# A change to a kernel

A Trainium2 kernel in raw Bass. Each change is traced through the code before it is run; then its result is given, and at the end why.

## The inputs

From the reference program:

~~~python
kernel_name = 'mk_conv_attn_hybrid_d2_conv_nhwc768_r4_42ea50'
~~~

The reference program's inputs, by name, type and shape:

~~~text
x: float32 [8, 16, 16, 192]
L0_conv_n1_w: float32 [192]
L0_conv_n1_b: float32 [192]
L0_conv_qkv_w: float32 [192, 576]
L0_conv_qkv_b: float32 [576]
L0_conv_proj_w: float32 [192, 192]
L0_conv_proj_b: float32 [192]
L0_conv_rel_pos_h: float32 [27, 16]
L0_conv_rel_pos_w: float32 [27, 16]
L0_conv_n2_w: float32 [192]
L0_conv_n2_b: float32 [192]
L0_conv_lin1_w: float32 [192, 768]
L0_conv_lin1_b: float32 [768]
L0_conv_lin2_w: float32 [768, 192]
L0_conv_lin2_b: float32 [192]
L1_attn_W_qkv: float32 [192, 576]
L1_attn_b_qkv: float32 [576]
L1_attn_W_out: float32 [192, 192]
L1_attn_b_out: float32 [192]
L1_ffn_phi: float32 [4, 256, 192]
L1_ffn_w1: float32 [4, 192, 768]
L1_ffn_b1: float32 [4, 768]
L1_ffn_w2: float32 [4, 768, 192]
L1_ffn_b2: float32 [4, 192]
~~~

## The kernel

This version passes the check below. Parts that the changes do not touch are left out, as marked.

~~~python
from contextlib import ExitStack
import concourse.bass as bass
from concourse import mybir
P = 128
F32 = mybir.dt.float32
F32R = mybir.dt.float32r
BF16 = mybir.dt.bfloat16
ALU = mybir.AluOpType
ACT = mybir.ActivationFunctionType
AX = mybir.AxisListType
B, H, W, D = 8, 16, 16, 192
T = H * W
TT = T // P
PAIRS = B // 2
NT = 2 * TT
N = NT * P
R1 = D - P
MLP = 4 * D
MC = MLP // P
WS, NH, HD = 14, 12, 16
G, HG = 3, 4
HP = NH // 2
HALF = WS // 2
QT = HALF * WS
# ... lines 25 to 34 left out
REL_BANKS = (2, 4, 5, 1), (7, 3, 6, 0)
AH, AD = 3, 64
NE, NS = 4, 256
ST = NE * NS // P
# ... lines 39 to 42 left out
CPHI = CA + 3 * D
CW1 = CPHI + NE * NS
WALL = CW1 + NE * MLP
CHUNK = 256
N1, CQB, CKB, N2, L1B = (2 * G + n for n in (0, 4, 6, 8, 12))
E1B = L1B + MC
NCHUNK = WALL // CHUNK
QKV_CHUNKS = -(-CL1 // CHUNK)
QKV = QKV_CHUNKS * CHUNK
A_CHUNKS = CW1 // CHUNK
# ... lines 53 to 55 left out
def build(nc, x, xe, wall0, wall1, rel, wp, w2a, w2e, bias_cols, bias_rows, b2r, c_ident, c_keys,
          c_border, c_mask, out):
    with ExitStack() as ctx:
        def sb(name, shape, dt=F32):
            return ctx.enter_context(nc.sbuf_tensor(name, shape, dt))
        def sem(name):
            return ctx.enter_context(nc.semaphore(name))
        xres = sb("xres", [P, B * TT, D])
        ws = sb("ws", [P, 4, CW1], F32R)
        with nc.sbuf_tensor("room", [P, 4 * (WALL - CW1)], F32) as room:
            pass
        wx = sb("wx", [P, 4, WALL - CW1], F32R)
        xs = sb("xs", [P, 3, N + P + 4 * QT], F32R)
        ident = sb("ident", [P, P])
# ... lines 70 to 76 stand in the diff
        mhalf = sb("mhalf", [P, NT + 1])
        xn = sb("xn", [P, NT + 1, 256])
        xt = sb("xt", [P, 2, N + P])
        nm = sb("nm", [P, 2, HG])
# ... lines 81 to 87 stand in the diff
            for shape in spec:
                size = 1
                for n in shape:
                    size *= n
                v = area[:, at:at + size]
                if len(shape) == 2:
                    v = v.rearrange("p (a b) -> p a b", b=shape[1])
                elif len(shape) == 3:
                    v = v.rearrange("p (a b c) -> p a b c", b=shape[1], c=shape[2])
                elif len(shape) == 4:
                    v = v.rearrange("p (a b c d) -> p a b c d", b=shape[1], c=shape[2], d=shape[3])
                got.append(v)
                at += size
            assert at <= AREA, at
            return got
        (qs, qb, ka, kae, pp, pt, xedge) = views([
            (2 * HP, T), (2 * HP, EREAL), (HP, 2, T), (HP, 2, EKEYS), (3, 2 * UH, EKEYS), (2, 2, 512), (D,)])
        ve = room[:, 0:NT * HP * VB].rearrange("p (t a c) -> p t a c", a=HP, c=VB)
        vee = room[:, NT * HP * VB:(NT + 3) * HP * VB].rearrange("p (t a c) -> p t a c", a=HP, c=VB)
        den = room[:, (NT + 3) * HP * VB:(NT + 3) * HP * VB + 2 * N].rearrange("p (u n) -> p u n", u=2)
        at = (NT + 3) * HP * VB + 2 * N
# ... lines 109 to 112 left out
        first = pp.rearrange("p a b c -> p (a b c)")[:, 0:2 * QKV].rearrange("p (k c) -> p k c", k=2)
        kc, kec = pt[:, 0, 1, 0:T], pt[:, 1, 0, 0:EKEYS]
        qraw = pp.rearrange("p a b c -> p (a b c)")[:, 0:G * N].rearrange("p (g n) -> p g n", g=G)
        (hT, w2l) = views([(MC, N), (MC, D)])
        CAT = MC * N + MC * D
        (_, cqk, cq2, cv, _, cp, cpt, co) = views([
            (CAT,), (2, 2, N), (2, 2, N), (2 * NT, AH, AD + 1), (376,), (2, 3 * P), (2, 3 * P), (NT, D)])
# ... lines 120 to 129 stand in the diff
        best = bc
        nrm, rrs = sb("nrm", [P, NT]), sb("rrs", [P, NT])
# ... lines 132 to 139 stand in the diff
            sem(n) for n in ("w_split", "q_hi", "q_lo"))
        ln_mv, ln_rstd, ln_xn, ln_tr, ln_tr_e, ln_xt, ln_xt_e, ln_hi, ln_split = (
            sem(n) for n in ("ln_mv", "ln_rstd", "ln_xn", "ln_tr", "ln_tr_e", "ln_xt", "ln_xt_e", "ln_hi", "ln_split"))
        a_q, a_k, a_v, a_qraw, a_ka, a_kb, a_ve, a_kae, a_rel, a_qa = (
            sem(n) for n in ("a_q", "a_k", "a_v", "a_qraw", "a_ka", "a_kb", "a_ve", "a_kae", "a_rel", "a_qa"))
        a_qw, a_qb, a_xw, a_hi = (
            sem(n) for n in ("a_qw", "a_qb", "a_xw", "a_hi"))
        a_s, a_nm, a_p, a_t, a_pta, a_o, a_own, a_on = (
            sem(n) for n in ("a_s", "a_nm", "a_p", "a_t", "a_pta", "a_o", "a_own", "a_on"))
        o_tr, o_td, o_ta, o_proj, o_res = (
            sem(n) for n in ("o_tr", "o_td", "o_ta", "o_proj", "o_res"))
        b_h, b_gelu, b_y, b_res, b_bias, ld_b = (
            sem(n) for n in ("b_h", "b_gelu", "b_y", "b_res", "b_bias", "ld_b"))
        c_qk, c_v, c_qt, c_ve, c_s, c_nm, c_p, c_t, c_pt, c_o = (
            sem(n) for n in ("c_qk", "c_v", "c_qt", "c_ve", "c_s", "c_nm", "c_p", "c_t", "c_pt", "c_o"))
        c_own, c_on = (
            sem(n) for n in ("c_own", "c_on"))
        d_l, d_ra, d_rt, d_pm, d_nm, d_bt, d_bc, d_cs, d_ce = (
            sem(n) for n in ("d_l", "d_ra", "d_rt", "d_pm", "d_nm", "d_bt", "d_bc", "d_cs", "d_ce"))
        d_ncm, d_dt, d_rc, d_own, d_dn, d_dtr, d_de, d_da = (
# ... lines 160 to 165 stand in the diff
            c0, c1 = wcols
            w_ = ws[:, :, c0:c1] if c0 < CW1 else wx[:, :, c0 - CW1:c1 - CW1]
            pairs = [(w_[:, 0], x0), (w_[:, 1], x0), (w_[:, 0], x1), (w_[:, 2], x2), (w_[:, 3], x2)]
            for n, (wp_, xp_) in enumerate(pairs):
                l, r = (xp_, wp_) if weights_moving else (wp_, xp_)
                last = mm(out_, l, r, start=n == 0, stop=n == len(pairs) - 1)
            return last
        def xcols(a, b):
            return [xs[:, k, a:b] for k in range(3)]
        def scols(a, b):
            return [s[:, a:b] for s in slots]
# ... lines 177 to 186 left out
        from_one = dict(pe=(a_v, a_s, b_y, d_st, d_o, d_y, o_proj), dve=(o_res, b_res, a_on, d_res, d_ye, d_ss),
                        act=(b_gelu, d_gelu, a_pta))
        def start_counts(eng, name):
            for s_ in from_one[name]:
                eng.sem_inc(s_, 1)
# ... lines 192 to 197 left out
        gate = [sem(f"gate_{n}") for n in ("pe", "dve", "pool")]
        def gated(eng, n):
            eng.sem_inc(gate[n], 1)
        def position_terms(copy, cols, q):
# ... lines 202 to 204 left out
            for r in range(HG):
                rows = slice(64 * (r % 2) + 32 * cols, 64 * (r % 2) + 32 * cols + 32)
                to = qs[rows, r // 2 * 2 * G:(r // 2 + 1) * 2 * G].rearrange("p a (y x) -> p a y x", x=W)
                to = to[:, :, :, 4 * q:4 * q + 4] if cols else to[:, :, 4 * q:4 * q + 4, :]
                last = copy(to, got[32 * r:32 * r + 32])
# ... lines 210 to 212 left out
        def _(sp):
            sp.dma_start(xres[:, 0:NT, :], x[0:N].rearrange("(t p) d -> p t d", p=P)).then_inc(ld_x, 16)
            sp.dma_start(xedge, xe[0]).then_inc(ld_x, 16)
            for k, wall in enumerate((wall0, wall1)):
                sp.dma_start(first[:, k], wall[:, 0:QKV]).then_inc(ld_q, 16)
            for dst, src in ((ident[:], c_ident), (bcol[:], bias_cols), (brow[:], bias_rows[:, 0:2, :]), (kc, c_keys),
                             (kec, c_border), (pt[:, 0, 0, 0:P], c_mask)):
                sp.dma_start(dst, src).then_inc(ld_c, 16)
            sp.wait_ge(setup_pool, 3)
            for r in range(HG):
                q = slice(32 * r, 32 * r + 32)
                sp.dma_start(relt[q, :, q], rel[q]).then_inc(ld_p, 16)
            sp.dma_start(xres[:, NT:, :], x[N:].rearrange("(t p) d -> p t d", p=P)).then_inc(ld_r, 16)
            sp.dma_start(wproj[:], wp).then_inc(ld_r, 16)
            for n in range(1, PAIRS):
                sp.wait_ge(ln_xn, n)
                sp.dma_start(xedge, xe[n]).then_inc(ld_e, 16)
            sp.wait_ge(o_res, 1 + 2 * PAIRS)
# ... lines 231 to 239 stand in the diff
            sp.wait_ge(stored, 16 * PAIRS)
        @block.gpsimd
        def _(pool):
            nc.gpsimd.memset(mhalf[:], -0.5).then_inc(setup_pool, 1)
            pool.wait_ge(setup_pool, 1)
            nc.gpsimd.memset(ot1[R1:P, :], 1.0).then_inc(setup_pool, 1)
            pool.wait_ge(setup_pool, 2)
            nc.gpsimd.memset(relt.rearrange("p a b -> p (a b)"), 0.0).then_inc(setup_pool, 1)
            pool.wait_ge(setup_pool, 3)
            def norm_scale(f, tiles, k):
                pool.wait_ge(ln_mv, f + 1)
                gated(pool, 2)
                nc.gpsimd.tensor_scalar(rstd[:, 0:tiles], mv[:, 0:tiles, 1], EPS, 1.0, ALU.add, ALU.mult)\
# ... lines 253 to 256 left out
            def split_chunk(c, k, experts=False, final=False):
                pool.wait_ge(ld_w, (c - QKV_CHUNKS) * 32 + 32)
                gated(pool, 2)
                to, cols = ws, bass.ds(c * CHUNK, CHUNK)
                if experts:
                    to, cols = wx, bass.ds(c * CHUNK - CW1, CHUNK)
                nc.gpsimd.tensor_copy(to[:, 0, cols], stage[:, 0, :]).then_inc(pool_own, 1)
                nc.gpsimd.tensor_copy(to[:, 2, cols], stage[:, 1, :]).then_inc(pool_own, 1)
# ... lines 265 to 270 left out
                pool.sem_inc(w_split, 1)
# ... lines 272 to 274 left out
                pool.dma_start(stage[:, 0, :], wall0[:, cols2]).then_inc(ld_w, 16)
                pool.dma_start(stage[:, 1, :], wall1[:, cols2]).then_inc(ld_w, 16)
            norm_scale(0, NT + 1, 1)
            pool.dma_start(stage[:, 0, :], wall0[:, QKV:QKV + CHUNK]).then_inc(ld_w, 16)
            pool.dma_start(stage[:, 1, :], wall1[:, QKV:QKV + CHUNK]).then_inc(ld_w, 16)
# ... lines 280 to 283 left out
            def body(it, nxt, chunks):
# ... lines 285 to 302 left out
                nc.gpsimd.tensor_copy(kef[:, :, EREAL // 2:EREAL], kf[:, :, WS * W:T]).then_inc(a_kae, 1)
                pool.wait_ge(a_qa, it * 4 + 4)
                pool.wait_ge(a_qw, it * 4 + 4)
                gated(pool, 2)
                nc.gpsimd.tensor_copy(qb[:, :, 0:EREAL // 2].rearrange("p a (y x) -> p a y x", x=EW),
                                      qs.rearrange("p a (y x) -> p a y x", x=W)[:, :, :, WS:W]).then_inc(a_qb, 1)
                nc.gpsimd.tensor_copy(qb[:, :, EREAL // 2:EREAL], qs[:, :, WS * W:T]).then_inc(a_qb, 1)
                if nxt:
                    norm_scale(it + 1, NT + 1, base + 1)
                for c in range(chunks):
                    split_chunk(it * per + QKV_CHUNKS + c, base + nxt + 4 * c)
# ... lines 314 to 317 left out
            chunk = A_CHUNKS
            def dispatch_combine(n):
                for s in range(ST):
                    pool.wait_ge(d_rc, n * ST + s + 1)
                    nc.gpsimd.tensor_tensor(dt_[:, s % 4], dt_[:, s % 4],
                                            rcs[:, 2 * s:2 * s + 2].unsqueeze(2).broadcast_to([P, 2, T]), ALU.mult)\
                        .then_inc(d_dn, 1)
# ... lines 325 to 330 stand in the diff
                        dispatch_combine(n - 1)
                    k1 += 1
                    norm_scale(4 * ph + n, NT, k1)
                    upto = min(NCHUNK, A_CHUNKS + max(0, 4 * ph + n - 4) + 2 * max(0, 4 * ph + n - 8))
                    if ph == 1 and n == 1:
                        pool.wait_ge(o_res, 1 + 2 * PAIRS)
                    while chunk < upto:
# ... lines 338 to 348 stand in the diff
                front_stats(f, n, tiles)
                front_scale(f, n, tiles, range(tiles), used)
            def front_stats(f, n, tiles):
                xt_ = tiles_of(n, tiles)
                if tiles > NT:
                    dve.wait_ge(ld_e, 16 * n)
                for j in range(tiles):
                    last = V.bn_stats(st6[:, j, :], xt_[j])
                last.then_inc(dve_own, 1)
                dve.wait_ge(dve_own, f + 1)
                gated(dve, 1)
                for j in range(tiles):
                    last = V.bn_aggr(mv[:, j, :], st6[:, j, :])
                last.then_inc(ln_mv, 1)
            def front_scale(f, n, tiles, js, used=()):
                xt_ = tiles_of(n, tiles)
                if js[0] == 0:
                    dve.wait_ge(ln_rstd, f + 1)
                    dve.wait_ge(ln_tr, 2 * f)
                    for s_, v_ in used:
                        dve.wait_ge(s_, v_)
                for j in js:
                    V.tensor_scalar(xn[:, j, 0:D], xt_[j], mv[:, j, 0:1], rstd[:, j:j + 1], ALU.subtract, ALU.mult)
                    last = V.tensor_scalar(xn[:, j, D:256], xt_[j][:, P:D], mv[:, j, 0:1], rstd[:, j:j + 1],
                                           ALU.subtract, ALU.mult)
                if js[-1] == tiles - 1:
                    last.then_inc(ln_xn, 1)
            def front_split(f, tiles, *used, parts=(0, 1, 2)):
                c = tiles * P
                if 0 in parts:
                    dve.wait_ge(ln_xt, 2 * f + 2)
                    if tiles > NT:
                        dve.wait_ge(ln_xt_e, f + 1)
                    for s_, v_ in used:
                        dve.wait_ge(s_, v_)
                    V.tensor_copy(xs[:, 0, 0:c], xt[:, 0, 0:c])
                    V.tensor_copy(xs[:, 2, 0:c], xt[:, 1, 0:c]).then_inc(ln_hi, 1)
# ... lines 386 to 391 left out
            def residual(it, banks, ready, n0, done):
                for b in range(2):
                    dve.wait_ge(ready, 2 * n0 + b + 2)
                    rows = xres[:, bass.ds(it * NT + 2 * b, 2), :]
                    V.tensor_tensor(rows, ps[:, banks[b], 0:2 * D].rearrange("p (t d) -> p t d", d=D), rows,
                                    ALU.add).then_inc(done, 1)
            def heads(v_):
                return v_.rearrange("p a (b c) -> p a b c", c=HD)[:, :, 0:5:4, :]
            dve.wait_ge(ld_x, 32)
            front_norm(0, 0, NT + 1)
            dve.wait_ge(ld_c, 16 * 6)
# ... lines 403 to 419 left out
            def tokens_split(it, nxt, part):
                if part == 0:
                    dve.wait_ge(a_v, 3 * it + 4)
                    dve.wait_ge(ln_xt, 2 * it + 3)
                    V.tensor_copy(xs[:, 0, 0:N], xt[:, 0, 0:N]).then_inc(a_hi, 1)
# ... lines 425 to 427 left out
                if part == 2:
                    dve.wait_ge(ln_xt, 2 * it + 4)
                    V.tensor_copy(xs[:, 2, 0:N], xt[:, 1, 0:N]).then_inc(ln_hi, 1)
# ... lines 431 to 435 left out
                if part == 4 and nxt:
                    dve.wait_ge(ln_xt_e, it + 2)
                    V.tensor_copy(xs[:, 0, N:N + P], xt[:, 0, N:])
                    V.tensor_copy(xs[:, 2, N:N + P], xt[:, 1, N:]).then_inc(a_hi, 1)
# ... lines 440 to 443 left out
            def body_a(it, nxt):
                dve.wait_ge(a_k, it * G + 1)
                for r in range(HG):
                    to = ka[64 * (r % 2):64 * (r % 2) + HD, r // 2 * G].rearrange("p i t -> p (i t)")
# ... lines 448 to 471 left out
                def scaled(d):
                    dve.wait_ge(a_own, it * OUTS + d + 1)
                    for p in range(2):
                        rows, parts, keys, i, h = unit(2 * d + p)
# ... lines 476 to 479 left out
                        to = (ot0 if h < 4 else ot1)[at]
# ... lines 481 to 490 left out
                for u in range(UNITS + 6):
                    if u < UNITS:
                        rows, parts, keys, i, h = unit(u)
# ... lines 494 to 504 left out
                    front = (it + 1, it + 1, NT + 1) if nxt else (PAIRS, 0, NT)
                    if u == 0:
                        if nxt:
                            dve.wait_ge(ld_r, 32)
# ... lines 509 to 517 left out
            def body_b(it, nxt):
# ... lines 519 to 521 left out
                V.tensor_tensor(rows, rows, brow[:, 0, :].unsqueeze(1).broadcast_to([P, NT, D]), ALU.add).then_inc(b_bias, 1)
# ... lines 523 to 528 left out
            def front_low(f, used):
                for s_, v_ in used:
                    dve.wait_ge(s_, v_)
                dve.wait_ge(ln_xt, 2 * f + 1)
                V.tensor_tensor(xs[:, 1, 0:N], ps[:, 7, :], xs[:, 0, 0:N].bitcast(F32), ALU.subtract).then_inc(ln_hi, 1)
                dve.wait_ge(ln_xt, 2 * f + 2)
# ... lines 535 to 549 left out
            def normal(w):
# ... lines 551 to 558 left out
                V.tensor_tensor(co[:, 2 * b:2 * b + 2, AD * h:AD * h + AD], po[:, :, 0:AD],
                                rs[:, w % 2, 0:2].unsqueeze(2).broadcast_to([P, 2, AD]), ALU.mult).then_inc(c_on, 1)
# ... lines 561 to 572 left out
            front_scale(*front_of(1), range(0, NT))
            for w in range(CUNITS):
# ... lines 575 to 577 left out
                if u == 2 and it + 2 <= PAIRS:
                    front_stats(*front_of(it + 2))
                if u >= 4 and it + 1 < PAIRS:
                    values_out(it + 1, u - 4, 6)
                if u >= 4 and it + 2 <= PAIRS:
                    front_scale(*front_of(it + 2), range(2 * u - 8, 2 * u - 6))
                if w:
                    normal(w - 1)
                if u == (1 if it == 0 else 0):
                    front_low(2 * PAIRS + it + 1, [(c_v, 2 * it + 2)])
                if u == 3 and it:
                    image_residual(it - 1, 1)
                if u == 5:
# ... lines 591 to 596 stand in the diff
                        V.tensor_tensor(best, ct[:, 0, :], ct[:, 1, :], ALU.max).then_inc(d_pm, 1)
                    else:
                        dve.wait_ge(d_pm, it * (ST - 1) + s - 1)
                        V.tensor_tensor(best, best, ct[:, s, :], ALU.max).then_inc(d_pm, 1)
                def least(s):
                    dve.wait_ge(d_ra, it * ST + s + 1)
                    V.tensor_reduce(ncm[:, 2 * s:2 * s + 2], ct[:, s, :].rearrange("p (b t) -> p b t", b=2),
                                    AX.X, ALU.max, negate=True).then_inc(d_ncm, 1)
                def inverse(v):
                    dve.wait_ge(d_dt, it * ST + v + 1)
                    V.reciprocal(rcs[:, 2 * v:2 * v + 2], csum[:, 2 * v:2 * v + 2]).then_inc(d_rc, 1)
                def turned_weights(v):
                    dve.wait_ge(d_dtr, it * ST + v + 1)
                    V.tensor_copy(dd[:, :, :, v * P:(v + 1) * P],
# ... lines 611 to 633 left out
                for s in range(3, ST):
# ... lines 635 to 639 left out
                V.tensor_copy(bc, ps[:, 5, :]).then_inc(d_bc, 1)
                for h in range(2):
                    for b in range(2):
                        dve.wait_ge(d_sh, it * 4 + 2 * h + b + 1)
                        bank = slot_bank(b, h)
                        V.tensor_tensor(slot_cols(slots[1], b, h), ps[:, bank, :].rearrange("p (e s) -> p e s", e=2),
                                        slot_cols(slots[0], b, h).bitcast(F32), ALU.subtract)
# ... lines 647 to 662 stand in the diff
                    dve.wait_ge(d_o, 1 + it * 2 + k + 1)
                    po = ps[:, 6 + k, 0:2 * (D + 1)].rearrange("p (t c) -> p t c", c=D + 1)
                    V.reciprocal(rrs[:, 2 * k:2 * k + 2], po[:, :, D]).then_inc(d_own, 1)
                    dve.wait_ge(d_own, it * 2 + k + 1)
                    for t in range(2):
                        xt_ = xres[:, it * NT + 2 * k + t, :]
                        V.scalar_tensor_tensor(xt_, po[:, t, 0:D], rrs[:, 2 * k + t:2 * k + t + 1], xt_,
                                               ALU.mult, ALU.add).then_inc(d_res, 1)
            loop(dve, body_d)
        @block.scalar
        def _(act):
            A = nc.scalar
            start_counts(act, "act")
            def front_turned(f, tiles, affine):
                for k in range(3 if tiles > NT else 2):
                    front_turned_part(f, affine, k)
            def front_turned_part(f, affine, k):
                def norm(k):
                    if not affine:
                        return {}
                    return dict(scale=bcol[:, affine + k:affine + k + 1], bias=bcol[:, affine + 2 + k:affine + 3 + k])
                if k == 0:
                    act.wait_ge(ln_split, f)
                if k < 2:
                    act.wait_ge(ln_tr, 2 * f + k + 1)
                    A.activation(xt[:, k, 0:N], ps[:, 7, :], ACT.Identity, **norm(k)).then_inc(ln_xt, 1)
                else:
                    act.wait_ge(ln_tr_e, f + 1)
                    for k in range(2):
                        last = A.activation(xt[:, k, N:N + P], ps[:, 7, k * P:k * P + P], ACT.Identity, **norm(k))
                    last.then_inc(ln_xt_e, 1)
            act.wait_ge(ld_q, 32)
# ... lines 695 to 697 left out
            act.wait_ge(ld_c, 16 * 6)
# ... lines 699 to 705 left out
            for a in range(HP):
                for r in (0, 1):
                    src = slice(32 * (2 * (a // G) + r), 32 * (2 * (a // G) + r) + HD)
                    last = A.activation(kae[64 * r:64 * r + HD, a, :, EREAL:EKEYS],
                                        kec[src, EREAL:EKEYS].unsqueeze(1).broadcast_to([HD, 2, EPAD]), ACT.Identity,
                                        bias=bcol[src, G + a % G:G + 1 + a % G])
            last.then_inc(setup_act, 1)
            def body_a(it, nxt):
                for g in range(G):
                    act.wait_ge(a_q, it * G + g + 1)
                    A.activation(qraw[:, g, :], ps[:, g, :], ACT.Identity, bias=bcol[:, g:g + 1]).then_inc(a_qraw, 1)
                for g in (1, 2):
                    act.wait_ge(a_k, it * G + g + 1)
                    for r in range(HG):
                        to = ka[64 * (r % 2):64 * (r % 2) + HD, r // 2 * G + g].rearrange("p i t -> p (i t)")
                        last = A.activation(to, ps[32 * r:32 * r + HD, G + g, :], ACT.Identity, scale=HD ** -0.5,
                                            bias=bcol[32 * r:32 * r + HD, G + g:G + g + 1])
                    last.then_inc(a_kb, 1)
                for q in range(4):
                    act.wait_ge(a_rel, it * 4 + q + 1)
                    position_terms(A.copy, 0, q).then_inc(a_qa, 1)
                base = it * UNITS
                for u in range(UNITS + 2):
                    if u >= 2:
                        v = u - 2
                        rows, parts, keys, i, h = unit(v)
# ... lines 732 to 737 left out
                    if u < UNITS:
                        rows, parts, keys, i, h = unit(u)
# ... lines 740 to 752 left out
            def body_b(it, nxt):
                act.wait_ge(b_y, 1 + it * 2)
                for m in range(MC):
                    act.wait_ge(b_h, it * MC + m + 1)
# ... lines 757 to 760 left out
            def keys_out(j, k, bank):
# ... lines 762 to 764 left out
                if k == 0:
                    A.activation(cqk[:, j % 2, 0, :], ps[:, bank, :], ACT.Identity, scale=AD ** -0.5,
                                 bias=bcol[:, CQB:CQB + 1]).then_inc(c_qt, 1)
# ... lines 768 to 770 left out
                else:
                    for b in range(2):
                        rows, cols = slice(AD * b, AD * b + AD), slice(T * b, T * b + T)
                        A.activation(cq2[rows, j % 2, 0, 0:T], ps[0:AD, bank, cols], ACT.Identity, scale=AD ** -0.5,
                                     bias=bcol[0:AD, CQB + 1:CQB + 2])
                        last = A.activation(cq2[rows, j % 2, 1, 0:T], ps[AD:P, bank, cols], ACT.Identity,
                                            bias=bcol[AD:P, CKB + 1:CKB + 2])
# ... lines 778 to 785 left out
            def turned_out(w):
# ... lines 787 to 789 left out
                A.activation(cpt[:, w % 2, :], ps[:, 3 + w % 2, 0:3 * P], ACT.Copy).then_inc(c_pt, 1)
            def front_high(f, k, last_v):
# ... lines 792 to 794 left out
                A.activation(xs[:, 2 * k, 0:N], ps[:, 7 - k, :], ACT.Copy).then_inc(ln_xt, 1)
            def image_out(it, b):
# ... lines 797 to 799 left out
                A.activation(ot0[:, T * b:T * b + T], ps[:, 7, 0:T], ACT.Copy)
                A.activation(ot1[0:R1, T * b:T * b + T], ps[0:R1, 7, T:2 * T], ACT.Copy).then_inc(o_ta, 1)
# ... lines 802 to 804 left out
            for w in range(CUNITS):
# ... lines 806 to 813 left out
                turned_out(w)
                if turn:
                    front_high(2 * PAIRS + it + 1, 1, 2 * it + 2)
                if more and u == 2:
                    keys_out(it + 1, 1, 7)
                if u == 1 and it:
                    image_out(it - 1, 1)
                if u == 4:
                    image_out(it, 0)
            image_out(PAIRS - 1, 1)
            def body_d(it, nxt):
                for s in range(ST + 1):
                    if s < ST:
                        act.wait_ge(d_l, it * ST + s + 1)
                        A.activation(ct[:, s, :], ps[:, logit_bank(s), :], ACT.Copy).then_inc(d_ra, 1)
                    if 1 <= s:
                        v = s - 1
                        act.wait_ge(d_ncm, it * ST + v + 1)
                        if v >= 4:
                            act.wait_ge(d_dtr, it * ST + v - 3)
                        for b in range(2):
                            last = A.activation(dt_[:, v % 4, b, :], ct[:, v, b * T:b * T + T], ACT.Exp,
                                                bias=ncm[:, 2 * v + b:2 * v + b + 1],
                                                accum_out=csum[:, 2 * v + b:2 * v + b + 1])
                        last.then_inc(d_dt, 1)
                for v in range(4, ST):
                    act.wait_ge(d_dtr, it * ST + v + 1)
                    A.activation(dd[:, :, :, v * P:(v + 1) * P],
                                 ps[:, 6 + v % 2, :].rearrange("p (b j c) -> p b j c", b=2, c=P), ACT.Copy)\
                        .then_inc(d_da, 1)
                for h in range(2):
                    for b in range(2):
                        act.wait_ge(d_st, 1 + it * 4 + 2 * h + b + 1)
                        bank = slot_bank(b, h)
                        A.activation(slot_cols(slots[0], b, h), ps[:, bank, :].rearrange("p (e s) -> p e s", e=2), ACT.Copy)
# ... lines 849 to 861 stand in the diff
            loop(act, body_d)
        @block.tensor
# ... lines 864 to 869 stand in the diff
            def front_turn_part(f, k, *free):
                if k == 0:
                    pe.wait_ge(ln_xn, f + 1)
                    for s_, v_ in free:
                        pe.wait_ge(s_, v_)
                pe.wait_ge(ln_xt, 2 * f + k)
                if k < 2:
                    for j in range(NT):
                        last = tr(ps[:, 7, j * P:j * P + P], xn[:, j, k * P:k * P + P], ident[:])
                    last.then_inc(ln_tr, 1)
                else:
                    for k in range(2):
                        last = tr(ps[:, 7, k * P:k * P + P], xn[:, NT, k * P:k * P + P], ident[:])
                    last.then_inc(ln_tr_e, 1)
            pe.wait_ge(ld_c, 16 * 6)
            front_turn(0, NT + 1)
            pe.wait_ge(ld_p, 16 * HG)
# ... lines 887 to 903 left out
            def values(d, n):
                rows, parts, keys, i, h = unit(2 * d)
                at, vc = n * parts * rows, slice(n * 3 * HD, n * 3 * HD + 4 * HD)
                for k in range(2) if parts == 2 else ((2, 0, 1), (0, 1, 2))[n]:
                    for p in range(2):
# ... lines 909 to 914 left out
                        else:
                            part = slice(64 * k, 64 * k + 64)
# ... lines 917 to 919 left out
            def queries(g):
                product(ps[:, g, :], (CQ + g * P, CQ + g * P + P), xcols(0, N)).then_inc(a_q, 1)
            def keys_of(g):
                product(ps[:, 3 + g, :], (CK + g * P, CK + g * P + P), xcols(0, N)).then_inc(a_k, 1)
            def body_a(it, nxt):
# ... lines 925 to 928 left out
                for step in range(4):
# ... lines 930 to 936 left out
                    for k in range(4):
                        at = 4 * step + k
                        for cols in range(2):
                            rows = q4.rearrange("p a (y x) -> p a y x", x=W)
                            to = ps[:, REL_BANKS[cols][step], 0:384]
                            to = to.rearrange("p (a y k) -> p k a y", k=4, a=2 * G)[:, k] if cols else \
# ... lines 943 to 956 left out
                product(ps[:, V_BANKS[2], 0:D], (CV, CV + D), xcols(N, N + P), True).then_inc(a_v, 1)
                base = it * UNITS
                for u in range(UNITS + 4):
                    if u < UNITS:
                        rows, parts, keys, i, h = unit(u)
# ... lines 962 to 971 left out
                    if 2 <= u < UNITS + 2:
                        v = u - 2
                        rows, parts, keys, i, h = unit(v)
# ... lines 975 to 989 left out
                    if u >= 4:
                        d, n = (u - 4) // 2, (u - 4) % 2
                        if n == 0:
# ... lines 993 to 997 left out
                            if d in (1, 3):
                                pe.wait_ge(ln_xt, 2 * it + 3 + d // 2)
# ... lines 1000 to 1030 left out
            pe.wait_ge(ld_r, 32)
# ... lines 1032 to 1034 left out
            def body_b(it, nxt):
                pe.wait_ge(ln_split, it + (PAIRS + 1))
                for m in range(MC):
                    pe.wait_ge(b_gelu, 1 + it * MC + max(0, m - 3))
                    product(ps[:, m % 4, :], (CL1 + m * P, CL1 + m * P + P), xcols(0, N)).then_inc(b_h, 1)
                front_turn_part(it + (PAIRS + 1), 0)
                pe.wait_ge(ld_l2, 16)
                pe.wait_ge(b_gelu, 1 + it * MC + MC - 1)
                pe.wait_ge(b_res, 1 + it * 2)
                for j in range(NT):
                    dst = ps[:, 4 + j // 2, (j % 2) * D:(j % 2) * D + D]
                    for m in range(MC):
                        if j == 0 and m == MC - 1:
                            pe.wait_ge(b_gelu, 1 + it * MC + MC)
# ... lines 1049 to 1054 left out
            def keys(j, k, bank):
                product(ps[:, bank, :], (CA + k * P, CA + k * P + P), xcols(0, N)).then_inc(c_qk, 1)
# ... lines 1057 to 1061 left out
            def scores(w):
# ... lines 1063 to 1079 left out
                for q, k, bank in two:
                    mm(bank.rearrange("p (a b) -> p a b", b=P)[:, 0:3:2], identb[:],
                       maskb[:].unsqueeze(1).broadcast_to([P, 2, P]), start=False, stop=True).then_inc(c_s, 1)
# ... lines 1083 to 1125 left out
            pe.wait_ge(b_res, 1 + 2 * PAIRS)
# ... lines 1127 to 1184 left out
            def body_d(it, nxt):
                pe.wait_ge(ln_split, it + (3 * PAIRS + 1))
                def to_slots(b, h, part):
# ... lines 1188 to 1190 left out
                    if part:
                        last.then_inc(d_st, 1)
                def logits(s):
                    if s >= 6:
                        pe.wait_ge(d_ra, it * ST + s - 5)
                    product(ps[:, logit_bank(s), :], (CPHI + s * P, CPHI + s * P + P), xcols(0, N)).then_inc(d_l, 1)
                def turn_weights(v):
# ... lines 1198 to 1200 left out
                    pe.wait_ge(d_dn, it * ST + v + 1)
# ... lines 1202 to 1218 left out
                for k in range(4):
                    gated(pe, 0)
# ... lines 1221 to 1223 left out
                pe.wait_ge(d_pm, it * (ST - 1) + ST - 1)
# ... lines 1225 to 1228 left out
                gated(pe, 0)
                to_slots(0, 1, 0)
                pe.wait_ge(d_nm, it + 1)
                for n in range(NT):
                    last = tr(ps[:, 5, n * P:n * P + P], nrm[:, n:n + 1].broadcast_to([P, P]), ident[:])
                last.then_inc(d_bt, 1)
                to_slots(0, 1, 1)
                pe.wait_ge(d_bc, it + 1)
# ... lines 1237 to 1271 stand in the diff
                        last.then_inc(d_o, 1)
            loop(pe, body_d)
INPUTS = ("x", "xe", "wall0", "wall1", "rel", "wp", "w2a", "w2e", "bias_cols", "bias_rows", "b2r", "c_ident", "c_keys",
          "c_border", "c_mask")
def lay_out(v):
    import numpy as np
    f = np.float32
# ... lines 1279 to 1287 left out
    wall = np.concatenate([
        spread(qkv[:, 0:D]), spread(qkv[:, D:2 * D]), qkv[:, 2 * D:], v["c_lin1_w"],
        aq[:, 0:P], aq[:, D:D + P], aq[:, P:D], aq[:, D + P:2 * D], aq[:, 2 * D:],
        v["f_phi"].reshape(NE * NS, D).T, v["f_w1"].transpose(1, 0, 2).reshape(D, NE * MLP)], 1)
# ... lines 1292 to 1330 left out
    got = dict(
# ... lines 1332 to 1334 left out
        w2e=v["f_w2"].reshape(NE * MC, P, D).transpose(1, 0, 2), bias_cols=cols,
# ... lines 1336 to 1349 left out
~~~

## The check

Each version is built for the chip and then run in the instruction-level simulator with its race detector on. The run must end, and the outputs must be finite and agree with the reference within bounds. A version can fail by a data race, a semaphore race, a deadlock, NaN or inf, wrong values, a read of memory that it has not written, or a refusal by the build. The simulator fills memory that was never written with NaN and refuses most reads of bytes that still belong to an earlier tile.

## Change 1, to the kernel above

~~~diff
--- before.py
+++ after.py
@@ -70,7 +70,9 @@
         wproj = sb("wproj", [P, 2, 2, D])
         bcol = sb("bcol", [P, 48])
         brow = sb("brow", [P, 2, D])
-        stage = sb("stage", [P, 2, CHUNK])
+        with nc.sbuf_tensor("stage", [P, 2, CHUNK], F32) as stage:
+            pass
+        stage_r = sb("stage_r", [P, 2, CHUNK], F32R)
         st6 = sb("st6", [P, NT + 1, 6])
         mv = sb("mv", [P, NT + 1, 2])
         rstd = sb("rstd", [P, NT + 1])
@@ -81,7 +83,9 @@
         rs = sb("rs", [P, 2, HG])
         cnm = nm.rearrange("p a b -> p (a b)").rearrange("p (a b) -> p a b", b=2)
         AREA = 16640
-        area = sb("area", [P, AREA])
+        with nc.sbuf_tensor("area", [P, AREA], F32) as area:
+            pass
+        rounded = sb("rounded", [P, AREA], F32R)
         ps = ctx.enter_context(nc.psum_tensor("ps", [P, 8, 512], F32))
         def views(spec):
             got, at = [], 0
@@ -120,10 +124,25 @@
         CU = 2 * AH
         CORDER = (0, 0), (0, 1), (0, 2), (1, 2), (1, 0), (1, 1)
         CUNITS = PAIRS * CU
-        (dd, dt_, _, ct, bc, w2x, b2row) = views([
+        (dd, dt_, _, ct, bc, _, b2row) = views([
             (2, 2, NE * NS), (4, 2, T), (ST * 2,), (ST, N), (N,), (NE * MC, D), (NE, D)])
         yy = area[:, 0:2 * ST * (D + 1)].rearrange("p (b s d) -> p b s d", b=2, d=D + 1)
-        hTd = area[:, 2 * ST * (D + 1):2 * ST * (D + 1) + MC * N].rearrange("p (a b) -> p a b", b=N)
+        HAT = 2 * ST * (D + 1)
+        W2AT = 4 * NE * NS + 8 * T + 2 * ST + ST * N + N
+        w2s = rounded[:, W2AT:W2AT + NE * MC * D].rearrange("p (e c) -> p e c", e=2)
+        W2C = MC * 2 * D
+        raw = area[:, 0:MC * D].rearrange("p (m d) -> p m d", d=D)
+        parts = rounded[:, MC * D:MC * D + W2C]
+        w2_kept = nc.dram_tensor("w2_kept", [P, NE, W2C], F32R, kind="Internal").ap()
+        def high(e, m):
+            v_ = xs[:, m, N:2 * N] if m < 2 and e % 2 else rounded[:, HAT + m * N:HAT + m * N + N]
+            return v_.rearrange("p (b t) -> p b t", b=2)
+        def low(e, m):
+            if m < 2 and e % 2:
+                return stage_r[:] if m else xs[:, 2, N:2 * N].rearrange("p (b t) -> p b t", b=2)
+            if m < 4:
+                return ws[:, 3, m * N:m * N + N].rearrange("p (b t) -> p b t", b=2)
+            return ws[:, 2 * m - 8:2 * m - 6, NE * 2 * NS:NE * 2 * NS + T]
         slots = [ws[:, k, 0:NE * 2 * NS] for k in range(3)]
         dstat = sb("dstat", [P, 3, 2 * ST])
         ncm, csum, rcs = (dstat[:, k, :] for k in range(3))
@@ -132,8 +151,8 @@
         identb = sb("identb", [P, P], BF16)
         maskb = sb("maskb", [P, P], BF16)
         ot0, ot1 = area[:, AREA - 2 * N:AREA - N], area[:, AREA - N:AREA]
-        ld_x, ld_w, ld_c, ld_l2, ld_w2, ld_p, ld_e, ld_q, ld_r = (
-            sem(n) for n in ("ld_x", "ld_w", "ld_c", "ld_l2", "ld_w2", "ld_p", "ld_e", "ld_q", "ld_r"))
+        ld_x, ld_w, ld_c, ld_l2, ld_p, ld_e, ld_q, ld_r = (
+            sem(n) for n in ("ld_x", "ld_w", "ld_c", "ld_l2", "ld_p", "ld_e", "ld_q", "ld_r"))
         setup_dve, setup_pool, setup_act, dve_own, pool_own = (
             sem(n) for n in ("setup_dve", "setup_pool", "setup_act", "dve_own", "pool_own"))
         w_split, q_hi, q_lo = (
@@ -160,6 +179,8 @@
             sem(n) for n in ("d_ncm", "d_dt", "d_rc", "d_own", "d_dn", "d_dtr", "d_de", "d_da"))
         d_st, d_sh, d_ss, d_h, d_gelu, d_y, d_ye, d_o, d_res, stored = (
             sem(n) for n in ("d_st", "d_sh", "d_ss", "d_h", "d_gelu", "d_y", "d_ye", "d_o", "d_res", "stored"))
+        d_hh, d_hl, d_yo, ld_b2, ld_raw, w2_hi, w2_lo, w2_out, ld_w2_even, ld_w2_odd = (
+            sem(n) for n in ("d_hh", "d_hl", "d_yo", "ld_b2", "ld_raw", "w2_hi", "w2_lo", "w2_out", "ld_w2_even", "ld_w2_odd"))
         mm = nc.tensor.matmul
         def product(out_, wcols, xcols, weights_moving=False):
             x0, x1, x2 = xcols
@@ -231,9 +252,17 @@
             sp.dma_start(w2l, w2a).then_inc(ld_l2, 16)
             sp.dma_start(brow[:, 0, :], bias_rows[:, 2, :]).then_inc(ld_b, 16)
             sp.wait_ge(o_res, 1 + 4 * PAIRS)
-            sp.dma_start(w2x, w2e).then_inc(ld_w2, 16)
-            sp.dma_start(b2row, b2r).then_inc(ld_w2, 16)
+            sp.dma_start(b2row, b2r).then_inc(ld_b2, 16)
+            def fetch_w2(k):
+                if k >= 2:
+                    sp.wait_ge(d_y, 1 + 4 * k)
+                sp.dma_start(w2s[:, k % 2], w2_kept[:, k % NE]).then_inc((ld_w2_even, ld_w2_odd)[k % 2], 16)
+            sp.wait_ge(w2_out, 16 * NE)
+            for k in range(2):
+                fetch_w2(k)
             for it in range(PAIRS):
+                for k in range(NE * it + 2, min(NE * it + 6, NE * PAIRS)):
+                    fetch_w2(k)
                 sp.wait_ge(d_res, 1 + NT * (it + 1))
                 sp.dma_start(out[it * N:(it + 1) * N].rearrange("(t p) d -> p t d", p=P),
                              xres[:, it * NT:(it + 1) * NT, :]).then_inc(stored, 16)
@@ -325,6 +354,20 @@
                 pool.wait_ge(d_bc, n + 1)
                 for s in range(ST):
                     nc.gpsimd.tensor_tensor(ct[:, s, :], ct[:, s, :], bc, ALU.add).then_inc(d_cs, 1)
+            def fetch_raw(e):
+                pool.dma_start(raw, w2e[:, e * MC:e * MC + MC, :]).then_inc(ld_raw, 16)
+            def keep_parts(e):
+                pool.wait_ge(ld_raw, 16 * (e + 1))
+                if e:
+                    pool.wait_ge(w2_out, 16 * e)
+                hi, lo = (parts.rearrange("p (m h d) -> p m h d", m=MC, h=2)[:, :, h, :] for h in range(2))
+                nc.gpsimd.tensor_copy(hi, raw).then_inc(w2_hi, 1)
+                pool.wait_ge(w2_hi, e + 1)
+                nc.gpsimd.tensor_tensor(lo, raw, hi.bitcast(F32), ALU.subtract).then_inc(w2_lo, 1)
+                pool.wait_ge(w2_lo, e + 1)
+                pool.dma_start(w2_kept[:, e], parts).then_inc(w2_out, 16)
+                if e + 1 < NE:
+                    fetch_raw(e + 1)
             for ph in range(1, 4):
                 for n in range(PAIRS):
                     if ph == 3 and n:
@@ -338,11 +381,17 @@
                         split_chunk(chunk, k1, experts=chunk >= A_CHUNKS, final=chunk == NCHUNK - 1)
                         k1 += 4
                         chunk += 1
+                    if ph == 2:
+                        if n == 0:
+                            pool.wait_ge(b_res, 1 + 2 * PAIRS)
+                            fetch_raw(0)
+                        keep_parts(n)
             dispatch_combine(PAIRS - 1)
         @block.vector
         def _(dve):
             V = nc.vector
             start_counts(dve, "dve")
+            dve.sem_inc(d_hl, 4)
             def tiles_of(n, tiles):
                 return [xres[:, n * NT + j, :] for j in range(NT)] + ([xedge] if tiles > NT else [])
             def front_norm(f, n, tiles, used=()):
@@ -591,6 +640,13 @@
                     image_residual(it, 0)
             normal(CUNITS - 1)
             image_residual(PAIRS - 1, 1)
+            def add_up(it, e, g):
+                n = it * 4 * NE + 4 * e + g
+                dve.wait_ge(d_y, 5 + n + 1)
+                y_ = yy[:, g // 2, 2 * e + g % 2, 0:D]
+                V.tensor_tensor(y_, ps[:, 4 + g % 2, 0:D], b2row[:, e, :], ALU.add).then_inc(d_yo, 1)
+                dve.wait_ge(d_yo, n + 1)
+                V.tensor_tensor(y_, ps[:, 4 + g % 2, D:2 * D], y_, ALU.add).then_inc(d_ye, 1)
             def body_d(it, nxt):
                 def larger(s):
                     if s == 1:
@@ -647,16 +703,25 @@
                         V.tensor_tensor(slot_cols(slots[2], b, h)[R1:P],
                                         ps[R1:P, bank + 1, :].rearrange("p (e s) -> p e s", e=2),
                                         slot_cols(slots[2], b, h)[R1:P].bitcast(F32), ALU.subtract).then_inc(d_ss, 1)
+                front = it + (3 * PAIRS + 1), it + 1, NT
                 if nxt:
-                    front_norm(it + (3 * PAIRS + 1), it + 1, NT, [(d_st, 1 + 4 * it + 4)])
+                    front_stats(*front)
                 for e in range(NE):
-                    for b in range(2):
-                        dve.wait_ge(d_y, 1 + it * 2 * NE + 2 * e + b + 1)
-                        if e + b == 0:
-                            V.memset(yy[:, :, :, D:D + 1], 1.0)
-                        V.tensor_tensor(yy[:, b, 2 * e:2 * e + 2, 0:D],
-                                        ps[:, 4 + b, 0:2 * D].rearrange("p (s d) -> p s d", d=D),
-                                        b2row[:, e, :].unsqueeze(1).broadcast_to([P, 2, D]), ALU.add).then_inc(d_ye, 1)
+                    for m in range(MC):
+                        n = it * NE * MC + e * MC + m
+                        dve.wait_ge(d_gelu, 1 + n + 1)
+                        V.tensor_tensor(low(e, m), ps[:, (e * MC + m) % 4, :].rearrange("p (b t) -> p b t", b=2),
+                                        high(e, m).bitcast(F32), ALU.subtract).then_inc(d_hl, 1)
+                        if e and m < 4:
+                            add_up(it, e - 1, m)
+                    if e == 0:
+                        dve.wait_ge(ld_b2, 16)
+                        V.memset(yy[:, :, :, D:D + 1], 1.0)
+                    if nxt and e < 2:
+                        front_scale(*front, range(2 * e, 2 * e + 2), [(d_st, 1 + 4 * it + 4)])
+                    if e == 3:
+                        for g in range(4):
+                            add_up(it, e, g)
                     if nxt and e == 3:
                         front_split(it + (3 * PAIRS + 1), NT, (d_l, ST * it + ST))
                 for k in range(2):
@@ -849,13 +914,18 @@
                         A.activation(slot_cols(slots[2], b, h), ps[:, bank + 1, :].rearrange("p (e s) -> p e s", e=2),
                                      ACT.Copy).then_inc(d_sh, 1)
                 for e in range(NE):
-                    if nxt and e in (1, 2):
-                        front_turned_part(it + (3 * PAIRS + 1), 0, e - 1)
-                    act.wait_ge(d_y, 1 + it * 2 * NE + 2 * e)
                     for m in range(MC):
+                        if nxt and e == 3 and m == 2:
+                            front_turned_part(it + (3 * PAIRS + 1), 0, 0)
                         act.wait_ge(d_h, it * NE * MC + e * MC + m + 1)
-                        A.activation(hTd[:, m, :], ps[:, (e * MC + m) % 4, :], ACT.Gelu_apprx_tanh,
-                                     bias=bcol[:, E1B + e * MC + m:E1B + e * MC + m + 1]).then_inc(d_gelu, 1)
+                        if m in (0, 2):
+                            act.wait_ge(d_y, (1 if m == 0 else 5) + it * 4 * NE + 4 * e)
+                        hidden = ps[:, (e * MC + m) % 4, :].rearrange("p (b t) -> p b t", b=2)
+                        bias = bcol[:, E1B + e * MC + m:E1B + e * MC + m + 1]
+                        A.activation(high(e, m), hidden, ACT.Gelu_apprx_tanh, bias=bias).then_inc(d_hh, 1)
+                        A.activation(hidden, hidden, ACT.Gelu_apprx_tanh, bias=bias).then_inc(d_gelu, 1)
+                if nxt:
+                    front_turned_part(it + (3 * PAIRS + 1), 0, 1)
                 for s in range(ST):
                     act.wait_ge(d_cs, it * ST + s + 1)
                     A.activation(ct[:, s, :], ct[:, s, :], ACT.Exp).then_inc(d_ce, 1)
@@ -864,6 +934,7 @@
         def _(pe):
             tr = nc.tensor.transpose
             start_counts(pe, "pe")
+            pe.sem_inc(d_y, 4)
             def front_turn(f, tiles):
                 for k in range(3 if tiles > NT else 2):
                     front_turn_part(f, k)
@@ -1237,35 +1308,53 @@
                 for part in range(2):
                     gated(pe, 0)
                     to_slots(1, 1, part)
-                pe.wait_ge(ld_w2, 32)
                 pe.wait_ge(w_split, NCHUNK - QKV_CHUNKS)
                 pe.wait_ge(d_ss, 1 + it * 4 + 2)
+                def hidden(e, m):
+                    if e == 0 and m == 2:
+                        pe.wait_ge(d_ss, 1 + it * 4 + 4)
+                    pe.wait_ge(d_hl, it * NE * MC + e * MC + m + 1)
+                    product(ps[:, (e * MC + m) % 4, :], (CW1 + (e * MC + m) * P, CW1 + (e * MC + m) * P + P),
+                            scols(512 * e, 512 * e + 512)).then_inc(d_h, 1)
+                def outputs(e, g):
+                    b, s = g // 2, g % 2
+                    if 4 * e + g >= 2:
+                        pe.wait_ge(d_ye, 1 + it * 4 * NE + 4 * e + g - 1)
+                    to = ps[:, 4 + s, 0:2 * D]
+                    for m, part in ((0, 0), (0, 1), (1, 0), (1, 1), (2, 0), (2, 1), (3, 0), (3, 1), (4, 0), (4, 1), (5, 1), (5, 0)):
+                        w_ = w2s[:, e % 2, m * 2 * D:(m + 1) * 2 * D]
+                        if part == 0:
+                            if g == 0:
+                                pe.wait_ge(d_hh, it * NE * MC + e * MC + m + 1)
+                                gated(pe, 0)
+                            last = mm(to, high(e, m)[:, b, s * P:s * P + P], w_, start=m == 0, stop=m == MC - 1)
+                        else:
+                            if g == 0:
+                                pe.wait_ge(d_hl, 4 + it * NE * MC + e * MC + m + 1)
+                                gated(pe, 0)
+                            mm(to[:, 0:D], low(e, m)[:, b, s * P:s * P + P], w_[:, 0:D], start=False, stop=False)
+                    last.then_inc(d_y, 1)
                 for e in range(NE):
-                    for m in range(MC):
-                        if e == 0 and m == 2:
-                            pe.wait_ge(d_ss, 1 + it * 4 + 4)
-                        pe.wait_ge(d_gelu, 1 + it * NE * MC + max(0, e * MC + m - 3))
-                        product(ps[:, (e * MC + m) % 4, :], (CW1 + (e * MC + m) * P, CW1 + (e * MC + m) * P + P),
-                                scols(512 * e, 512 * e + 512)).then_inc(d_h, 1)
-                    pe.wait_ge(d_gelu, 1 + it * NE * MC + e * MC + MC - 1)
-                    pe.wait_ge(d_ye, 1 + it * 2 * NE + 2 * e)
-                    for b in range(2):
-                        for s in range(2):
-                            for m in range(MC):
-                                if b + s == 0 and m == MC - 1:
-                                    pe.wait_ge(d_gelu, 1 + it * NE * MC + e * MC + MC)
-                                last = mm(ps[:, 4 + b, s * D:s * D + D], hTd[:, m, b * T + s * P:b * T + s * P + P],
-                                          w2x[:, e * MC + m, :], start=m == 0, stop=m == MC - 1)
-                        last.then_inc(d_y, 1)
-                    if nxt and e < 2:
-                        front_turn_part(it + (3 * PAIRS + 1), e)
-                pe.wait_ge(d_ye, 1 + it * 2 * NE + 2 * NE - 2)
+                    for m in range(2 if e else 0, MC):
+                        hidden(e, m)
+                    if e + 1 < NE:
+                        for m in range(2):
+                            hidden(e + 1, m)
+                    pe.wait_ge((ld_w2_even, ld_w2_odd)[e % 2], 16 * (it * 2 + e // 2 + 1))
+                    gated(pe, 0)
+                    for g in range(4):
+                        outputs(e, g)
+                    if nxt and e >= 2:
+                        front_turn_part(it + (3 * PAIRS + 1), e - 2)
+                pe.wait_ge(d_ye, 1 + it * 4 * NE + 4 * NE - 4)
                 for n in range(NT):
                     for s in range(ST):
                         if n == 0:
                             pe.wait_ge(d_ce, it * ST + s + 1)
                         if n == 0 and s == ST - 2:
-                            pe.wait_ge(d_ye, 1 + it * 2 * NE + 2 * NE)
+                            pe.wait_ge(d_ye, 1 + it * 4 * NE + 4 * NE)
+                        if nxt and n == 2 and s == 0:
+                            pe.wait_ge(ln_xt, 2 * (it + (3 * PAIRS + 1)) + 2)
                         last = mm(ps[:, 6 + n // 2, (n % 2) * (D + 1):(n % 2 + 1) * (D + 1)], ct[:, s, n * P:n * P + P],
                                   yy[:, n // 2, s, :], start=s == 0, stop=s == ST - 1)
                     if n % 2:
~~~

### Trace

1. Hunks in order.
 - `stage`: its allocation is closed, and `stage_r` (F32R) is opened on the freed bytes.
 - `area`: same pattern, with `rounded` F32R over it.
 - Views: `w2x` and `hTd` go; `w2s`, `raw`, `parts`, DRAM `w2_kept`, `high` and `low` come.
 - Semaphores: `ld_w2` goes; ten new ones come.
 - SP: loads `b2row`, then fetches `w2_kept` into two `w2s` slots.
 - Pool: `fetch_raw` and `keep_parts` during `ph == 2`.
 - DVE: `d_hl` is started at 4; `add_up`, the `low` subtractions and the front work move.
 - ACT: GELU runs twice, once into `high` and once in place in PSUM.
 - PE: `d_y` gets 4 more; `hidden`/`outputs` replace the old loops; extra `ln_xt` wait.

2. Do the aliases line up? `stage` and `stage_r` are both 2·256·4 = 2048 bytes per partition, and `area` and `rounded` are both 16640 words. Each is released immediately before its twin is allocated, the pattern of `room`/`wx`. There is no growth. Closes.

3. Offsets. HAT = 2·8·193 = 3088, so `high` ends at 3088+3072 = 6160, where `ct` begins (4096+2048+16 = 6160). W2AT = 4096+2048+16+4096+512 = 10768; `w2s` takes 4608 words to 15376, where `b2row` begins. One slot is 6·384 = 2304 and two make 4608. `xs` is 512+128+392 = 1032 wide, so N:2N = 512:1024 fits. By `wall`, CPHI = 960+768+576 = 2304; `low` for m = 4, 5 ends at 2048+256 = 2304. All fit.

4. Hidden banks 0..3. `d_hl` starts at 4. PE for n = 0 needs 1. For n = 4 it needs 5, which is low(0) done, the last reader of bank 0. For n = 23 it needs 24, which is low(19). Each frees the right bank. `outputs` needs 4+n+1, low(n) itself. Closes.

5. Can `high`/`low` be overwritten while still in use? `d_y` starts at 1+4 = 5. ACT at e=1, m=0 needs 1+4 = 5, met at once, and its target is `xs`, not the `rounded` slot of expert 0. At e=1, m=2 it needs 9: four groups of expert 0 are complete. At e=2, m=0 it needs 9, again expert 0 complete. For it=1, e=0, m=0 it needs 17, which is twelve groups, through expert 2; expert 3 has m 0 and 1 in `xs`/`stage_r`. DVE follows via `d_gelu`. Closes.

6. Output banks 4 and 5. Group n waits `d_ye >= 1 + ... 4e+g-1`, which is n-1 adds done, so group n-2 with the same bank is read. `start=m == 0` occurs once per group on all 384 columns, then low adds to 0:D; this is one accumulation group per bank. `add_up(it, e-1, m)` waits 5+n+1, the start value plus n+1 groups. Does this form a cycle? DVE at e=1, m=0 does low(1,0), then waits for outputs(0,0). PE has issued hidden(1,0) and hidden(1,1) before it and needs only low(0,·). No cycle here.

7. Two activations on one bank: the first writes `high`, the second rewrites `hidden` in place as F32. PSUM takes 4-byte writes from ScalarE, DVE waits for the second, and that queue is strict FIFO. No conflict found.

8. `w2s` reuse. Fetch k ≥ 2 waits `d_y >= 1+4k`: start 5 plus 4(k-1) groups, so expert k-2+1 = k-1 would be complete. Resolved: 1+4k-5 = 4(k-1) groups completed means experts 0..k-2, the previous user of slot k%2. PE waits 16·(2it + e//2 + 1) on the parity's own semaphore, so two transfers do not share a count. Closes.

9. Operand legality of the new DMAs. `fetch_raw` reads `w2e` into `raw`, a view of the F32 `area`, issued from Pool. `pool.dma_start(w2_kept[:, e], parts)` has an F32R destination, also from Pool. The third is `sp.dma_start(w2s[:, k % 2], w2_kept[:, k % NE])`. Here `w2s` is cut from `rounded`, declared F32R, and `w2_kept` is declared F32R too. Are equal dtypes enough? The Trainium skill, on the DMA page (SWDGE vs HWDGE vs iDMA), says a float32r source is taken as float32, so a float32r destination always counts as a cast, and casting belongs to the GpSimd path only, enforced at build time. SP is the hardware path. There is no `.bitcast(F32)` on either side of this line. The printed SP loads of the passing code go to F32 views (`xres`, `first`, `ident`, `bcol`, `brow`, `wproj`, `w2l`, `w2x`), so none of them shows the opposite. This instruction is emitted at k = 0 on every build.

10. Independently, who waits for the last write-out of `parts`? `keep_parts(3)` issues its DMA reading words 1152:3456 at the end of `ph == 2`. Pool waits `w2_out` only up to 48. The one wait for 64 is on SP. The D phase writes `dd`, words 0:4096 of the same area, on DVE and ACT after `d_dtr`, reached through `d_dn`, `d_rc`, `d_dt`, none of which includes the DMA's completion. `w2_out` is a new name, so left-out unchanged lines cannot wait on it. PE's wait on the fetched weights comes after all `to_slots` reads of `dd`, too late to guard. The access stays unordered.

11. Start of `raw`: the words 0:3456 lie in the reserved first 4224 words of the C views, and `b_res >= 1 + 2 * PAIRS` covers the last readers of `hT`/`w2l`. `stage_r` is first written after PE's wait on all of `w_split`. Both close.

12. Weighing. Two faults remain: the SP transfer to an F32R destination, and the unguarded last `parts` DMA against `dd`. The first would stop the build before any simulation; the second would show only if the build lets the first through. The forecast is a refusal by the build, with the data race as second choice.

Verdict before the run: the build refuses it (chance of passing: 8 in 100).

### Result

The version was refused by the build.

~~~text
ValueError: only gpsimd can initiate dmas that cast (dtypes that differ, or float32r to float32r), but attempted to cast in_=AP(tensor=DRamTensorHandle(name='w2_kept', shape=VecI64([128, 4, 2304]), dtype=dt.float32r, base_partition=0, manual_sbuf_range=None, manual_base_name=None, donated_from=None), offset=0, ap=[[9216, 128], [1, 2304]], const_val=None, runtime_checks=(), dep_tracking_offset=None) to out=AP(tensor=SBTensorHandle(name='rounded', shape=VecI64([128, 16640]), dtype=dt.float32r, base_partition=0, manual_sbuf_range=None, manual_base_name=None, donated_from=None), offset=10768, ap=[[16640, 128], [1, 2304]], const_val=None, runtime_checks=(), dep_tracking_offset=None)
  line 1436, in kernel: build(nc, **args, out=out)
  line 233, in build: @block.sync
  line 262, in _: fetch_w2(k)
  line 259, in fetch_w2: sp.dma_start(w2s[:, k % 2], w2_kept[:, k % NE]).then_inc((ld_w2_even, ld_w2_odd)[k % 2], 16)
~~~

## Trying a fix

Step 9 found it: `fetch_w2` issues from `block.sync` a copy of float32r `w2_kept` to float32r `rounded` at offset 10768, which only gpsimd may start. Step 10's unguarded last `parts` write is mended too: Pool takes the fetches and waits `w2_out` for 64.

~~~diff
--- before.py
+++ after.py
@@ -254,14 +254,5 @@
             sp.wait_ge(o_res, 1 + 4 * PAIRS)
             sp.dma_start(b2row, b2r).then_inc(ld_b2, 16)
-            def fetch_w2(k):
-                if k >= 2:
-                    sp.wait_ge(d_y, 1 + 4 * k)
-                sp.dma_start(w2s[:, k % 2], w2_kept[:, k % NE]).then_inc((ld_w2_even, ld_w2_odd)[k % 2], 16)
-            sp.wait_ge(w2_out, 16 * NE)
-            for k in range(2):
-                fetch_w2(k)
             for it in range(PAIRS):
-                for k in range(NE * it + 2, min(NE * it + 6, NE * PAIRS)):
-                    fetch_w2(k)
                 sp.wait_ge(d_res, 1 + NT * (it + 1))
                 sp.dma_start(out[it * N:(it + 1) * N].rearrange("(t p) d -> p t d", p=P),
@@ -355,4 +346,8 @@
                 for s in range(ST):
                     nc.gpsimd.tensor_tensor(ct[:, s, :], ct[:, s, :], bc, ALU.add).then_inc(d_cs, 1)
+            def fetch_w2(k):
+                if k >= 2:
+                    pool.wait_ge(d_y, 1 + 4 * k)
+                pool.dma_start(w2s[:, k % 2], w2_kept[:, k % NE]).then_inc((ld_w2_even, ld_w2_odd)[k % 2], 16)
             def fetch_raw(e):
                 pool.dma_start(raw, w2e[:, e * MC:e * MC + MC, :]).then_inc(ld_raw, 16)
@@ -387,5 +382,13 @@
                             fetch_raw(0)
                         keep_parts(n)
+                    if ph == 3:
+                        if n == 0:
+                            pool.wait_ge(o_res, 1 + 4 * PAIRS)
+                            pool.wait_ge(w2_out, 16 * NE)
+                        for k in range(max(0, NE * n - 2), NE * n + 2):
+                            fetch_w2(k)
             dispatch_combine(PAIRS - 1)
+            for k in range(NE * PAIRS - 2, NE * PAIRS):
+                fetch_w2(k)
         @block.vector
         def _(dve):
~~~

All float32r copies now start on gpsimd. Pool fetches 0 and 1 after `norm_scale(12, ...)`, then four per pair after the next front's scale and two at the end: 16 in all. Its wait for 64 precedes every `d_dn`, hence every write of `dd`. The new risk is a Pool wait cycle, but each `d_y` wait needs only work whose Pool inputs were issued earlier. Left-out lines and the never-run accumulation and activation paths remain the larger doubt. Chance of passing: 70 in 100.

The patched version passed the check.

The run confirms that the build accepts the fetches from Pool and that the check passes; the patched version was not run on a chip. The patch cures the fault. It gives up issue from SP: fetches 0 and 1 now follow `norm_scale` of front 12, and later ones hold Pool until their `d_y` counts. The `w2_out` wait for 64 was not tested alone, so the run does not prove its need.

## Why change 1 failed

The rule, from the message and from the DMA page of the Trainium skill: a float32r destination makes a DMA a cast, even from a float32r source, and a cast belongs to the GpSimd path. Before the change, SP loaded the expert weights into `w2x`, a view of the F32 `area`, so its destination was not float32r.

The second matter, which no run shows, has its own rule. A compute engine may overwrite a DMA's source only in an access ordered after the DMA's completion. Program order on Pool after the issue does not give that.

On a chip. The build refuses this version, so no program exists and nothing reaches a chip.

The trace in hindsight. The forecast was right, and step 9 decided it. Step 8 has a false passage: "so expert k-2+1 = k-1 would be complete". It is off by one and is set right in the same step: 4(k-1) groups cover experts 0 to k-2, so expert k-2, the slot's last user, is complete. Step 10 named a second fault, the unguarded store of `parts` (words 1152 to 3456) against `dd` (words 0 to 4096). The build stopped before any simulation, so no run showed it. The patched version waits for `w2_out` at 64 on Pool before its first `dispatch_combine`, and through `d_dn` and `d_dtr` that orders the store before the writes of `dd`.

To carry over. When a change adds a DMA on the sync or scalar queue to or from a float32r buffer, check both operands' dtypes: equal float32r on both sides still counts as a cast, which only gpsimd may start.
